# A change to a kernel

A Trainium2 kernel in raw Bass. Each change is traced through the code before it is run; then its result is given, and at the end why.

## The inputs

The reference program's inputs, by name, type and shape:

~~~text
x: float32 [64, 32, 512]
ctx_768: float32 [64, 257, 384]
L0_xattn_Wq: float32 [512, 1024]
L0_xattn_Wk: float32 [384, 1024]
L0_xattn_Wv: float32 [384, 1024]
L0_xattn_Wo: float32 [1024, 512]
L0_xattn_bo: float32 [512]
L0_attn_Wq: float32 [512, 1024]
L0_attn_Wk: float32 [512, 1024]
L0_attn_Wv: float32 [512, 1024]
L0_attn_Wo: float32 [1024, 512]
L0_attn_rel_bias_emb: float32 [32, 16]
L0_ffn_clip_x: float32 [1]
L0_ffn_clip_down: float32 [1]
L0_ffn_w_gate: float32 [1408, 512]
L0_ffn_w_up: float32 [1408, 512]
L0_ffn_w_down: float32 [512, 1408]
~~~

## The kernel

This version passes the check below. Parts that the changes do not touch are left out, as marked.

~~~python
from contextlib import ExitStack
import concourse.bass as bass
import numpy as np
from concourse import mybir
ALU = mybir.AluOpType
ACT = mybir.ActivationFunctionType
F32 = mybir.dt.float32
F32R = mybir.dt.float32r
BF16 = mybir.dt.bfloat16
I32 = mybir.dt.int32
AX_X = mybir.AxisListType.X
P = 128
EPS = 1e-5
RSQRT_SEED = 0x5F3759DF
ROUND = 1.5 * 2.0 ** 23
# ... lines 16 to 18 left out
        self.nc, self.at, self.end, self.where = nc, at, nc.sbuf_usable_end, {}
    def __call__(self, name, shape, dtype):
        size = int(np.prod(shape[1:])) * mybir.dt.size(dtype)
        self.where[name] = self.at
# ... lines 23 to 70 left out
    half, exact = BUCKETS // 2, BUCKETS // 4
# ... lines 72 to 117 left out
def gate_up_units(last=False):
# ... lines 119 to 131 left out
def build_kernel(nc, x, ctx_768, Wq, Wk, Wv, Wo, bo, a_Wq, a_Wk, a_Wv, a_Wo, rel_emb, clip_x, clip_down,
                 w_gate, w_up, w_down, out):
    NB, SQ, D = x.shape
    SK, DC = ctx_768.shape[1:]
    INNER = Wq.shape[1]
    HEADS, DH = 16, 64
    assert INNER == HEADS * DH and SQ == 32 and SK == 2 * P + 1
    TOK = NB * SQ
    TILES = TOK // P
    KD, KC, KI = D // P, DC // P, INNER // P
    SKP = SK + 1
    QSCALE = 1.0 / 8.0
    HID = w_gate.shape[0]
    FC = HID // P
    NCH = TOK // 512
# ... lines 147 to 149 left out
    out_rows = out.rearrange("b s d -> (b s) d")
    x1_dram = out_rows
    ctx = ExitStack()
    with ctx:
        def sem(name):
            return ctx.enter_context(nc.semaphore(name))
# ... lines 156 to 161 left out
        sb = Places(nc, base)
# ... lines 163 to 172 left out
        tiny = sb("tiny", [P, 16], F32)
        clips = sb("clips", [P, 2], F32)
        xmax = sb("xmax", [P, TILES], F32)
        PHASES = sb.at
        GROUP = 4
# ... lines 178 to 182 left out
        MIXED = sb.at
# ... lines 184 to 193 left out
        early = Places(nc, MIXED)
        wq = early("wq", [P, 2, KD, INNER], F32R)
        xnT = early("xnT", [P, 2, KD, GROUP, P], F32R)
        assert early.at <= HEADWORK
        wkT = early("wkT", [P, 2, KI, DC], F32R)
        qT = early("qT", [P, 2, KI, GROUP, P], F32R)
        STAGED = early.at
        assert sb.at <= STAGED
        staged = early("staged", [P, 4, GROUP, 2, HB], F32)
        x_in = early("x_in", [P, GROUP, D], F32)
        x_nrm4 = early("x_nrm4", [P, GROUP, D], F32)
        wk_raw = nc.alloc_sbuf_tensor_at("wk_raw", [P, KC, INNER], F32, offset=STAGED)
        rem_rows = nc.alloc_sbuf_tensor_at("rem_rows", [NB, DC], F32, offset=STAGED + KC * INNER * 4)
        sb = Places(nc, STAGED)
        wv = sb("wv", [P, KC, INNER], F32)
        wo_raw = nc.alloc_sbuf_tensor_at("wo_raw", [P, KI, D], F32, offset=sb.at)
        wo_low = sb("wo_low", [P, KI, D], F32R)
        wo_high = sb("wo_high", [P, KI, D], F32R)
        aT_low = sb("aT_low", [P, KI, P], F32R)
        aT_high = sb("aT_high", [P, KI, P], F32R)
        assert sb.at >= early.where["x_in"]
# ... lines 215 to 217 left out
        assert sb.at >= early.where["x_nrm4"]
        sb.at = max(sb.at, early.at)
# ... lines 220 to 226 left out
        c_raw1 = nc.alloc_sbuf_tensor_at("c_raw1", [P, 2, DC], F32, offset=X_BUFS)
# ... lines 228 to 230 left out
        sb = Places(nc, PHASES)
        KPB = P // BUCKETS
        w2_raw, w2_low, w2_high = {}, {}, {}
        def low_part(name, shape):
            w2_raw[name] = nc.alloc_sbuf_tensor_at(f"w2{name}_raw", shape, F32, offset=sb.at)
# ... lines 236 to 239 left out
        x_in2 = sb("x_in2", [P, GROUP, D], F32)
        high_part("q", [P, KD, INNER])
        for name, shape in (("k", [P, KD, INNER]), ("v", [P, KD, INNER]), ("o", [P, KI, D])):
# ... lines 243 to 249 left out
        spare = Places(nc, sb.where["v2_1"])
        w_stage = nc.alloc_sbuf_tensor_at("w_stage", [P, 2, D], F32, offset=spare.at)
        wd_stage = spare("wd_stage", [P, HID], F32)
        w_nat = nc.alloc_sbuf_tensor_at("w_nat", [P, 2, D], BF16, offset=spare.at)
        wd_nat = spare("wd_nat", [P, HID], BF16)
        w_turned = spare("w_turned", [P, FC, P], BF16)
        aT2 = sb("aT2", [P, 2, KI, P], F32R)
        assert spare.at <= sb.at
        bias = sb("bias", [P, HEADS, SQ], F32)
        x_res2 = sb("x_res2", [P, D], F32)
        assert sb.at == CT0_AT
        xnT2 = sb("xnT2", [P, 2, KD, GROUP, P], F32R)
        mx2 = sb("mx2", [P, GROUP, HEADS], F32)
        sum2 = sb("sum2", [P, HEADS], F32)
# ... lines 264 to 269 stand in the diff
        emb = nc.alloc_sbuf_tensor_at("emb", [P, KPB * HEADS], F32, offset=CT1_AT + P * SQ // KPB * 4)
        xn3_dram = nc.dram_tensor("normed_for_ffn", [GROUPS - 1, P, GROUP * D], F32, kind="Internal").ap()
        wd_dram = nc.dram_tensor("down_turned", [KD, P, HID], BF16, kind="Internal").ap()
        wgu_dram = nc.dram_tensor("gate_up_turned", [FC, P, 2 * KD * P], BF16, kind="Internal").ap()
        x2_all = nc.alloc_sbuf_tensor_at("x2_all", [P, TILES, D], F32, offset=PHASES)
        sb = Places(nc, PHASES)
        xn3_all = sb("xn3_all", [P, TILES, D], F32)
        wguT = sb("wguT", [P, FC, 2, KD, P], BF16)
        wdT = sb("wdT", [P, KD, FC, P], BF16)
        h_all = sb("h_all", [P, NCH, FC, 512], F32)
        xqT = sb("xqT", [P, KD, TOK], BF16)
        hq = [sb(f"hq{i}", [P, FC, 512], BF16) for i in range(2)]
        row = sb("row", [P, D], F32)
        gu_scale = sb("gu_scale", [P, 2 * FC], F32)
        hmax = sb("hmax", [P, NCH, FC], F32)
        sd_wide = sb("sd_wide", [P, KD, P], F32)
        assert sb.at <= CT0_AT + 2 * WIDE * KD * 4 and KD == NCH
        spare = Places(nc, sb.where["hq0"])
        x_stage = spare("x_stage", [P, 4, D], F32)
        xq_nat = spare("xq_nat", [P, 4, D], BF16)
# ... lines 290 to 298 stand in the diff
        s_wq = [sem(f"wq{h}_loaded") for h in range(2)]
        s_wvo = sem("wv_wo_bo_loaded")
        s_xres = sem("x_res_loaded")
        s_ctx = [sem(f"ctx{i}_loaded") for i in range(2)]
        s_out = sem("out_stored")
        s_const = sem("constants_ready")
        s_id16 = sem("bf16_identity_ready")
# ... lines 306 to 312 left out
        s_x2 = sem("x2_loaded")
# ... lines 314 to 317 left out
        s_blocks = sem("blocks_zeroed")
        s_pd = sem("probs_in_blocks")
        s_x3 = sem("x_normed_for_ffn")
        s_raw = sem("gate_up_rows_loaded")
        s_wclamp = sem("gate_up_clamped")
        s_wround = sem("gate_up_rounded")
        s_down_raw = sem("down_rows_loaded")
# ... lines 325 to 331 stand in the diff
        s_seen = sem("bank_seen")
        s_clip = sem("clips_loaded")
        s_step3 = sem("vector_step_ffn")
        s_sig = sem("clip_exponentials")
        s_amax = sem("own_max_ready")
        s_amax_all = sem("max_over_partitions")
        s_wide = sem("down_scales_wide")
        s_o = sem("output_tile_ready")
        s_store = [sem(f"output_stored{m}") for m in range(4)]
        s_gu = sem("gate_up_scales_ready")
        s_hmax = sem("hidden_max_ready")
        s_xin = sem("x_group_loaded")
        s_xp = sem("x_group_normed")
        s_lnp = sem("group_norm_step")
        s_wqhi = sem("wq_high_ready")
        s_wqlo = sem("wq_low_ready")
        s_staged = [sem(f"qk_slot{i}_stored") for i in range(4)]
        s_qraw = sem("qk_tile_loaded")
        s_qhi = sem("qk_high_ready")
# ... lines 351 to 357 left out
        s_ln2 = sem("output_norm_step")
# ... lines 359 to 370 left out
        class Stage:
# ... lines 372 to 378 left out
            def __call__(self, unit, t=0, section="first"):
                places, _, _ = self.sections[section]
                b, n = places[unit]
                return b, self.before(b, t, section, n)
            def before(self, b, t, section, n=0):
                _, per, at = self.sections[section]
                return per[b] * t + (at[b] + n)
        PLAN1 = [("project", project_units(), 0, 1), ("first", cross_units("first"), 0, 1),
                 ("loop", cross_units("loop"), 1, TILES - 2), ("last", cross_units("last"), TILES - 1, 1),
# ... lines 388 to 391 left out
        CHUNKS = (3, 4, 4, 4)
        assert sum(CHUNKS) == FC + KD
# ... lines 394 to 396 left out
        U3 = Stage(U2.end, [("first", x_units() + [(("ROW",), "t0")], 0, 1),
                            ("loop", gate_up_units(), 0, NCH - 1),
                            ("last", gate_up_units(last=True), NCH - 1, 1),
                            ("down", down_units(), 0, 1)])
# ... lines 401 to 406 left out
        def full(eng, place):
            b, n = place
            eng.wait_ge(filled[b], n + 1)
            return bank[b], drained[b]
        def taken(eng, place):
            b, n = place
            eng.wait_ge(drained[b], n + 2)
# ... lines 414 to 602 left out
        def act_high(act, place, out, in_):
            ps, _ = full(act, place)
            nc.scalar.activation(out, in_(ps), ACT.Copy).then_inc(copied[place[0]], 1)
# ... lines 606 to 615 left out
        def act_group_qk(act, s, j):
            wait_slot(act, s, j)
            for c in range(KC):
                ps, free = full(act, project(("QK", s, j, c, 0)))
                nc.scalar.activation(staged[:, j % 4, :, 0, c * P:(c + 1) * P], tokens_of(ps), ACT.Copy).then_inc(free, 1)
        def act_wq_high(act, h):
            half = slice(512 * h, 512 * h + 512)
            act.wait_ge(s_wq[h], 16)
            nc.scalar.activation(wq[:, 0, :, half], wq_raw[:, :, half], ACT.Copy, scale=QSCALE).then_inc(s_wqhi, 1)
# ... lines 625 to 630 left out
        def act_qk_high(act, t, rg):
            act.wait_ge(s_qraw, 16 * t + 16)
            nc.scalar.activation(qk[:, 0, rg, :, :, :].rearrange("p c b (h q) -> p h (c b) q", h=4),
                                 raw[:, :, rg, :].rearrange("p h (a q) -> p h a q", q=SQ), ACT.Copy).then_inc(s_qhi, 1)
        def act_last_key(act, b, batch):
            later = remT[:, :, :, b:]
            one = later[:, :, :, batch:batch + 1] if isinstance(batch, int) else later[:, :, :, bass.ds(batch, 1)]
            nc.scalar.activation(cT[b % 2][:, :, :, 2 * P:SK], one, ACT.Copy).then_inc(s_key, 1)
        def act_last_scalars(act, b, batch):
            later = rem_sum[:, :, b:]
            one = later[:, :, batch:batch + 1] if isinstance(batch, int) else later[:, :, bass.ds(batch, 1)]
            nc.scalar.activation(c_last[:, b % 2, :].rearrange("p (c a) -> p c a", a=1), one, ACT.Copy).then_inc(s_last, 1)
# ... lines 643 to 667 left out
        def act_wo_high(act, h):
            act.wait_ge(s_wvo, 48)
            nc.scalar.activation(wo_high[:, 4 * h:4 * h + 4, :], wo_raw[:, 4 * h:4 * h + 4, :], ACT.Copy).then_inc(s_wohi, 1)
        def act_probs_last(act, t, b, section):
# ... lines 672 to 675 left out
            ps, free = full(act, U1(("PL", b), t, section))
            nc.scalar.activation(p_last[:], ps[:], ACT.Copy).then_inc(free, 1)
# ... lines 678 to 681 left out
        def act_cross_tile(act, t, section):
            begun, more = section != "first", section != "last"
            def exp(b, rg):
                bk, _ = U1(("S", b, rg), t, section)
# ... lines 686 to 688 left out
            def scale(b, rg):
                act.wait_ge(s_rden, 16 * t + (4 * b + rg + 1))
                nc.scalar.activation(probs[b % 2][:, rg, 0:SK], probs[b % 2][:, rg, 0:SK], ACT.Copy,
                                     scale=rden[:, rg:rg + 1]).then_inc(s_scaled, 1)
# ... lines 693 to 741 left out
        def dve_low(dve, place, split, out, high, in_):
            bk, _ = place
# ... lines 744 to 747 left out
        class Chain:
            def __init__(self, dve, done, counter=s_dve):
                self.dve, self.done, self.n, self.counter = dve, done, 0, counter
            def step(self, ins):
                ins.then_inc(self.counter, 1)
                self.n += 1
            def link(self, ins):
                self.step(ins)
                self.dve.wait_ge(self.counter, self.done + self.n)
# ... lines 757 to 763 left out
        def rsqrt_of(ch, stats, ln, tiles):
# ... lines 765 to 767 left out
            mean, spread, var, half, r, y = (ln[:, i, tiles] for i in range(6))
# ... lines 769 to 785 left out
        def dve_group_norm(dve, s, x, out):
            for i in range(GROUP):
                nc.vector.tensor_scalar(out[:, i, :], x[:, i, :], group_ln[:, 0, i:i + 1], group_ln[:, 4, i:i + 1],
                                        ALU.subtract, ALU.mult).then_inc(s_xp, 1)
# ... lines 790 to 795 left out
        def dve_group_qk(dve, s, j):
            wait_slot(dve, s, j)
            for c in range(KC):
                ps, free = full(dve, project(("QK", s, j, c, 1)))
                nc.vector.tensor_copy(staged[:, j % 4, :, 1, c * P:(c + 1) * P], tokens_of(ps)).then_inc(free, 1)
        def dve_wq_low(dve, h):
            half = slice(512 * h, 512 * h + 512)
            dve.wait_ge(s_wqhi, h + 1)
            nc.vector.scalar_tensor_tensor(wq[:, 1, :, half], wq_raw[:, :, half], QSCALE, wq[:, 0, :, half].bitcast(F32),
                                           ALU.mult, ALU.subtract).then_inc(s_wqlo, 1)
# ... lines 806 to 811 left out
        def dve_qk_low(dve, t, rg, section=None):
# ... lines 813 to 866 left out
        def dve_attended(dve, t, b, m, section):
# ... lines 868 to 870 left out
            ps, free = full(dve, U1(("PV", b, m), t, section))
            nc.vector.scalar_tensor_tensor(oT[:, m, :, (b - 1) % 4, :], p_last[:].rearrange("p (s q) -> p s q", q=SQ),
                                           c_last[:, (b - 1) % 2, m:m + 1], ps[:].rearrange("p (s q) -> p s q", q=SQ),
                                           ALU.mult, ALU.add).then_inc(free, 1)
        def dve_x_out(dve, t, section):
            ps, free = full(dve, U1(("WO",), t, section))
            dve.wait_ge(s_xb, t)
            dve.wait_ge(s_out, 16 * t)
            nc.vector.tensor_tensor(x_out[:], ps[:], x_res[:], ALU.add).then_inc(free, 1)
        def dve_cross_tile(dve, t, section):
            begun, more = section != "first", section != "last"
            def row_max(b, rg):
                ps, _ = full(dve, U1(("S", b, rg), t, section))
# ... lines 884 to 887 left out
            def norm(b, rg):
                dve.wait_ge(s_rden, 16 * t + (4 * b + rg + 1))
                nc.vector.tensor_scalar(probs[b % 2][:, rg, 0:SK], probs[b % 2][:, rg, 0:SK], rden[:, rg:rg + 1], None,
                                        ALU.mult).then_inc(s_normed, 1)
# ... lines 892 to 894 left out
            for b in range(4):
# ... lines 896 to 898 left out
                if section == "first" and b == 0:
                    nc.vector.memset(cT[1][:, :, :, SK:SKP].bitcast(F32), 0.0)
                    nc.vector.tensor_tensor(rem_sum[:], remT[:, 0, :, :].bitcast(F32), remT[:, 1, :, :].bitcast(F32),
                                            ALU.add).then_inc(s_remsum, 1)
# ... lines 903 to 959 left out
        def pool_split(pool, t, b, section):
# ... lines 961 to 970 left out
            G = nc.gpsimd
            G.tensor_tensor(flat(c_nat[i][:, 0, :, :]), flat(c_raw[i][:]), zero[:].to_broadcast([P, 2 * DC]),
                            ALU.add).then_inc(s_chi, 1)
# ... lines 974 to 976 left out
        def pool_bias(pool, t):
            pool.wait_ge(s_xres, 16 * t)
            nc.gpsimd.tensor_tensor(x_res[:], x_res[:], bo_all[:], ALU.add).then_inc(s_xb, 1)
# ... lines 980 to 994 left out
        def sp_project_all(sp):
# ... lines 996 to 1029 left out
            sp.dma_start(bo_all[:], bo.rearrange("(a n) -> a n", a=1).to_broadcast([P, D])).then_inc(s_wvo, 16)
            sp.dma_start(x_res[:], rows(x_rows, 0)).then_inc(s_xres, 16)
        def sp_cross_tile(sp, t, section):
# ... lines 1033 to 1049 left out
            if begun:
                sp_x1(sp, t, section)
                sp.dma_start(x_res[:], rows(x_rows, t)).then_inc(s_xres, 16)
# ... lines 1053 to 1059 left out
        def rows(ap, t, ahead=0):
            later = ap[ahead * P:, :]
            return later[t * P:(t + 1) * P, :] if isinstance(t, int) else later[bass.ds(t * P, P), :]
# ... lines 1063 to 1189 left out
        def act_copy(act, place, out):
            ps, free = full(act, place)
            nc.scalar.activation(out, ps[:], ACT.Copy).then_inc(free, 1)
# ... lines 1193 to 1207 left out
        def act_round_weights(act, c):
# ... lines 1209 to 1213 left out
            if c < FC:
                act.wait_ge(s_wclamp, 2 * c + 2)
                nc.scalar.activation(w_nat[:], w_stage[:], ACT.Copy, bias=-ROUND).then_inc(s_wround, 1)
            else:
                act.wait_ge(s_dclamp, c - FC + 1)
                nc.scalar.activation(wd_nat[:], wd_stage[:], ACT.Copy, bias=-ROUND).then_inc(s_wround, 1)
# ... lines 1220 to 1222 left out
        def act_weight(act, name):
            act.wait_ge(s_w2[name], 16)
            for raw_, high in zip(halves(w2_raw[name]), halves(w2_high[name])):
                nc.scalar.activation(high, raw_, ACT.Copy).then_inc(s_whigh, 1)
        def act_self_all(act):
            ps, free = full(act, own(("BIAS",)))
            nc.scalar.activation(bias[:].rearrange("p h k -> p k h"), ps[:].rearrange("p (k h) -> p k h", h=HEADS),
                                 ACT.Copy).then_inc(free, 1)
# ... lines 1231 to 1268 left out
        def dve_self_scores(dve, s, j):
            if (s, j) == (0, 0):
                taken(dve, own(("BIAS",)))
            for par in range(2):
                head = 2 * j + par
                ps, free = full(dve, own(("SC", s, j, par)))
                nc.vector.tensor_tensor(pr2[:, :, head, :], ps[:, 0:GROUP * SQ].rearrange("p (t k) -> p t k", k=SQ),
                                        bias[:, head:head + 1, :].to_broadcast([P, GROUP, SQ]), ALU.add).then_inc(free, 1)
        def dve_self_max(dve, s, i, ch):
            V = nc.vector
            if i == 0:
                for par in range(2):
                    taken(dve, own(("SC", s, 7, par)))
            ch.link(V.tensor_reduce(mx2[:, i, :], pr2[:, i, :, :], AX_X, ALU.max))
# ... lines 1283 to 1285 left out
        def dve_self_probs(dve, s, i, ch):
            V = nc.vector
            dve.wait_ge(s_exp, GROUP * s + i + 1)
            ch.link(V.tensor_reduce(sum2[:], pr2[:, i, :, :], AX_X, ALU.add))
            ch.link(V.reciprocal(sum2[:], sum2[:]))
            ch.link(V.tensor_tensor(pr2[:, i, :, :], pr2[:, i, :, :],
                                    sum2[:].rearrange("p (h a) -> p h a", a=1).to_broadcast([P, HEADS, SQ]), ALU.mult))
            if s + i == 0:
                dve.wait_ge(s_blocks, 2)
            else:
                for n in range(2):
                    full(dve, own(("A2",) + ((s, i - 1) if i else (s - 1, 3)) + (n,)))
            for b in range(4):
                r = slice(SQ * b, SQ * b + SQ)
# ... lines 1300 to 1304 left out
        def dve_self_out(dve, s, i, ch2):
            V = nc.vector
            t = GROUP * s + i
            ps, free = full(dve, own(("WO2", s, i)))
            dve.wait_ge(s_xres, 16 * t + 16 * (TILES + 1))
            if t == 0:
                dve.wait_ge(s_out, 16 * (TILES + 1))
            if s and i == 0:
                dve.wait_ge(s_x3st, 16 * s)
            V.tensor_tensor(x_out4[:, i, :], ps[:], x_res2[:], ALU.add).then_inc(free, 1)
            taken(dve, own(("WO2", s, i)))
            ch2.step(V.bn_stats(out_stats[:, i, :], x_out4[:, i, :]))
# ... lines 1317 to 1322 stand in the diff
            for i in range(tiles.start, tiles.stop):
                t = GROUP * s + i
                dst = xn3_all[:, t, :] if last else x_out4[:, i, :]
                if not last:
                    dve.wait_ge(s_out, 16 * t + 16 * (TILES + 2))
                V.tensor_scalar(dst, x_out4[:, i, :], out_ln[:, 0, i:i + 1], out_ln[:, 4, i:i + 1], ALU.subtract,
                                ALU.mult).then_inc(s_x3, 1)
            for i in range(tiles.start, tiles.stop):
                t = GROUP * s + i
                dst = xn3_all[:, t, :] if last else x_out4[:, i, :]
                dve.wait_ge(s_x3, t + 1)
                ch2.step(V.tensor_reduce(xmax[:, t:t + 1], dst, AX_X, ALU.max, apply_absolute_value=True))
        def clamp(data, inverse, out, link):
            V = nc.vector
            link(V.tensor_scalar(data, data, inverse, 127.0, ALU.mult, ALU.min))
            return V.tensor_scalar(out, data, -128.0, ROUND, ALU.max, ALU.add)
        def clamp_rounded(data):
            return nc.vector.tensor_scalar(data, data, ROUND + 127.0, ROUND - 128.0, ALU.min, ALU.max)
        def dve_gate_up_weights(dve, c, ch):
            V = nc.vector
            if c >= FC:
                n = c - FC
                dve.wait_ge(s_down_raw, 16 * n + 16)
                ch.link(V.tensor_reduce(wrow[:, 0:1], wd_stage[:], AX_X, ALU.max, apply_absolute_value=True))
                ch.link(V.tensor_scalar(wrow[:, 2:3], wrow[:, 0:1], 1.0 / 127.0, None, ALU.mult))
                ch.step(V.tensor_scalar(down_scale[:, n:n + 1], wrow[:, 2:3], 1.0, None, ALU.mult))
                ch.link(V.reciprocal(wrow[:, 4:5], wrow[:, 2:3]))
                clamp(wd_stage[:], wrow[:, 4:5], wd_stage[:], ch.link).then_inc(s_dclamp, 1)
                return
            dve.wait_ge(s_raw, 32 * c + 32)
            ch.link(V.tensor_reduce(wrow[:, 0:2], w_stage[:], AX_X, ALU.max, apply_absolute_value=True))
            ch.link(V.tensor_scalar(wrow[:, 2:4], wrow[:, 0:2], 1.0 / 127.0, None, ALU.mult))
            ch.step(V.tensor_scalar(gu_wscale[:, :, c:c + 1], wrow[:, 2:4].rearrange("p (w a) -> p w a", a=1), 1.0,
                                    None, ALU.mult))
            ch.link(V.reciprocal(wrow[:, 4:6], wrow[:, 2:4]))
            for w in range(2):
                clamp(w_stage[:, w, :], wrow[:, 4 + w:5 + w], w_stage[:, w, :], ch.link).then_inc(s_wclamp, 1)
        def bf16_blocks(ps, width):
            return ps[:].bitcast(BF16)[:, 0:width].rearrange("p (k n) -> p k n", n=P)
        def dve_turned(dve, c):
            if c:
                dve.wait_ge(s_wgu, 16 * c)
            units = [("GUT", c)] if c < FC else [("DT", c - FC, part) for part in range(2)]
            for part, unit in enumerate(units):
                ps, free = full(dve, own(unit))
                k = FC - 8 if part else 8
                nc.vector.tensor_scalar(w_turned[:, 8 * part:8 * part + k, :], bf16_blocks(ps, 2 * D)[:, 0:k, :], 1.0, None,
                                        ALU.mult).then_inc(free, 1)
# ... lines 1371 to 1375 left out
        def dve_self_all(dve):
            ch, ch2 = Chain(dve, 0, s_dve), Chain(dve, 0, s_ln2)
            for s in range(GROUPS):
                more = s < GROUPS - 1
                for j in range(8):
                    if j:
                        dve_self_scores(dve, s, j - 1)
                    if j == 0 and s:
                        dve_out_rsqrt(dve, slice(0, GROUP), ch2)
                        dve_out_norm(dve, s - 1, slice(0, GROUP), ch2)
# ... lines 1386 to 1410 left out
                dve_self_out(dve, s, 0, ch2)
                dve_self_attended(dve, s, 1)
                dve_self_probs(dve, s, 2, ch)
                dve_self_out(dve, s, 1, ch2)
                if not more:
                    dve_out_rsqrt(dve, slice(0, 2), ch2)
                dve_self_attended(dve, s, 2)
                if more:
                    dve_self_x(dve, s + 1)
                dve_self_probs(dve, s, 3, ch)
                dve_self_out(dve, s, 2, ch2)
                dve_self_attended(dve, s, 3)
                if not more:
                    dve_out_norm(dve, s, slice(0, 2), ch2)
# ... lines 1425 to 1431 stand in the diff
            sp.dma_start(x_in2[:], x1_dram[s * WIDE:(s + 1) * WIDE, :].rearrange("(t p) d -> p t d", p=P)).then_inc(s_xin, 16)
        def load_chunk(sp, c):
            if c >= FC:
                sp.dma_start(wd_stage[:], rows(w_down, c - FC)).then_inc(s_down_raw, 16)
                return
            for w, src in enumerate((w_gate, w_up)):
                sp.dma_start(w_stage[:, w, :], rows(src, c)).then_inc(s_raw, 16)
        def store_turned(sp, c):
            if c < FC:
                taken(sp, own(("GUT", c)))
                sp.dma_start(wgu_dram[c], w_turned[:, 0:2 * KD, :].rearrange("p k n -> p (k n)")).then_inc(s_wgu, 16)
            else:
                for part in range(2):
                    taken(sp, own(("DT", c - FC, part)))
                sp.dma_start(wd_dram[c - FC], w_turned[:].rearrange("p k n -> p (k n)")).then_inc(s_wgu, 16)
        def sp_self_all(sp):
            load_chunk(sp, 0)
            full(sp, own(("BIAS",)))
            load_w2(sp, "v")
            load_w2(sp, "o")
            for s in range(GROUPS):
                more = s < GROUPS - 1
                if more:
                    for i in range(GROUP):
                        full(sp, own(("XT", s, i)))
                    sp.wait_ge(s_out, 16 * (GROUP * (s + 2) + 1))
                    load_x1_group(sp, s + 1)
                sp.dma_start(x_res2[:], rows(x1_dram, GROUP * s)).then_inc(s_xres, 16)
                if s:
                    sp.wait_ge(s_x3, GROUP * s)
                    sp.wait_ge(s_ln2, (GROUP + 18 + GROUP) * s)
                    sp.dma_start(xn3_dram[s - 1], x_out4[:].rearrange("p t d -> p (t d)")).then_inc(s_x3st, 16)
                first = sum(CHUNKS[:s])
                for c in range(first, first + CHUNKS[s]):
                    if c + 1 < first + CHUNKS[s]:
# ... lines 1467 to 1469 left out
                for i in range(GROUP):
                    t = GROUP * s + i
                    taken(sp, own(("WO2", s, i)))
                    sp.dma_start(rows(x1_dram, t), x_out4[:, i, :]).then_inc(s_out, 16)
                    if i < GROUP - 1:
                        sp.dma_start(x_res2[:], rows(x1_dram, t + 1)).then_inc(s_xres, 16)
                    if not more and i == 0:
                        sp.wait_ge(s_wgu, 16 * (FC + KD))
                        sp.dma_start(wdT[:].rearrange("p c k n -> p c (k n)"), wd_dram.rearrange("c p n -> p c n")).then_inc(s_wguback, 16)
                        sp.dma_start(wguT[:].rearrange("p c w k n -> p c (w k n)"), wgu_dram.rearrange("c p n -> p c n")).then_inc(s_wguback, 16)
                        sp.wait_ge(s_x3st, 16 * (GROUPS - 1))
                        sp.dma_start(xn3_all[:, 0:GROUP * (GROUPS - 1), :].rearrange("p (s t) d -> p s (t d)", t=GROUP),
# ... lines 1482 to 1488 stand in the diff
            pe.wait_ge(s_xround, 2 * turn + (half + 1))
            ps, done = empty(pe, U3(("XQ", half), n, section))
            for k in range(KD):
                for t in range(2):
                    m = pe.transpose(bf16_blocks(ps, 2 * D)[:, 2 * k + t, :], xq_nat[:, 2 * half + t, k * P:(k + 1) * P],
                                     ident16[:])
            m.then_inc(done, 1)
        def pe_gate_up(pe, n, section):
            for b in ("q0", "q1"):
                pe.wait_ge(drained[b], U3.before(b, n, section, 1))
            for i in range(FC):
                for w in range(2):
                    ps, done = empty(pe, U3(("GU"[w], i), n, section))
                    for k in range(KD):
# ... lines 1503 to 1510 stand in the diff
            for c in range(KD):
                m = pe.matmul(ps[:, c * P:(c + 1) * P], sd_wide[:, c, :], ident[:], start=True, stop=True)
            m.then_inc(done, 1)
            pe.wait_ge(s_wguback, 32)
            for half in range(2):
                pe_x(pe, half, 0, "first", 0)
            with pe.Fori(0, NCH - 1) as n:
                pe_gate_up(pe, n, "loop")
            pe_gate_up(pe, NCH - 1, "last")
            for n in range(NCH):
                banks = [empty(pe, U3(("DN", n, m), 0, "down")) for m in range(4)]
# ... lines 1522 to 1538 stand in the diff
            later = xn3_all[:, 2 * half:, :]
            act.wait_ge(s_xround, 2 * turn + (half - 1))
            act.sem_inc(s_seen, 1)
# ... lines 1542 to 1548 stand in the diff
            ps, free = full(act, U3(("XQ", half), n, section))
            act.sem_inc(s_seen, 1)
            first_token = turn * 512
            later = xqT[:, :, 256 * half:]
            dst = later[:, :, 0:256] if isinstance(turn, int) else later[:, :, bass.ds(first_token, 256)]
            nc.scalar.activation(dst, bf16_blocks(ps, 2 * D).rearrange("p (k t) n -> p k (t n)", t=2),
                                 ACT.Copy).then_inc(free, 1)
        def act_gate_up(act, n, section):
            for i in range(FC):
                empty(act, U3(("U", i), n, section))
# ... lines 1559 to 1600 stand in the diff
                return h_all[:, bass.ds(n, 1), i:i + 1, :].rearrange("p a b n -> p (a b n)")
            def h_max(i, count=2):
                taken(dve, U3(("U", i), n, section))
                first = i + 1 - count
                return V.tensor_reduce(hmax[:, bass.ds(n, 1), first:i + 1],
                                       h_all[:, bass.ds(n, 1), first:i + 1, :], AX_X, ALU.max, apply_absolute_value=True)
            for i in range(FC):
                taken(dve, U3(("G", i), n, section))
# ... lines 1609 to 1622 stand in the diff
            ch = Chain(dve, 0, s_step3)
            V.tensor_reduce(tiny[:, 4:5], xmax[:], AX_X, ALU.max).then_inc(s_amax, 1)
            V.tensor_copy(sd_wide[:], down_scale[:].rearrange("p (c a) -> p c a", a=1).to_broadcast([P, KD, P])).then_inc(s_wide, 1)
            dve.wait_ge(s_sig, 1)
            ch.link(V.tensor_scalar(tiny[:, 2:4], tiny[:, 0:2], 1.0, None, ALU.add))
            ch.link(V.reciprocal(tiny[:, 2:4], tiny[:, 2:4]))
            dve.wait_ge(s_amax_all, 1)
# ... lines 1630 to 1637 stand in the diff
            assert ch.n == BEFORE_LOOP3
            with dve.Fori(0, NCH - 1) as n:
                dve_gate_up(dve, n, "loop")
            dve_gate_up(dve, NCH - 1, "last")
            ch = Chain(dve, BEFORE_LOOP3, s_step3)
            dve.wait_ge(s_hmax, NCH)
            V.tensor_reduce(tiny[:, 8:9], hmax[:].rearrange("p a b -> p (a b)"), AX_X, ALU.max).then_inc(s_amax, 1)
# ... lines 1645 to 1694 stand in the diff
        @block.sync
        def _(sp):
            sp_project_all(sp)
            sp_cross_tile(sp, 0, "first")
            with sp.Fori(1, TILES - 1) as t:
                sp_cross_tile(sp, t, "loop")
            sp_cross_tile(sp, TILES - 1, "last")
            sp.wait_ge(s_blocks, 1)
            for i in range(KPB):
                sp.dma_start(emb[BUCKETS * i:BUCKETS * (i + 1), HEADS * i:HEADS * (i + 1)], rel_emb).then_inc(s_emb, 16)
# ... lines 1705 to 1708 left out
        def _(pool):
            G = nc.gpsimd
            G.memset(ident[:], 0.0).then_inc(s_pool, 1)
            G.memset(zero[:], 0.0).then_inc(s_const, 1)
            pool.wait_ge(s_pool, 1)
            G.affine_select(out=ident[:], in_=ident[:], compare_op=ALU.not_equal, fill=1.0, base=0,
                            pattern=[[-1, P]], channel_multiplier=1).then_inc(s_const, 1)
            pool.wait_ge(s_const, 2)
            pool_cross_tile(pool, 0, "first")
            with pool.Fori(1, TILES - 1) as t:
                pool_cross_tile(pool, t, "loop")
            pool_cross_tile(pool, TILES - 1, "last")
            full(pool, U1(("S", 3, 3), TILES - 1, "last"))
            G.memset(emb[:], 0.0).then_inc(s_blocks, 1)
            pool_bias(pool, TILES)
            full(pool, U1(("WO",), TILES, "tail"))
            G.memset(pd2[:], 0.0).then_inc(s_blocks, 1)
            pool_ffn(pool)
        @block.tensor
        def _(pe):
# ... lines 1729 to 1732 left out
            pe_cross_tile(pe, 0, "first")
            with pe.Fori(1, TILES - 1) as t:
                pe_cross_tile(pe, t, "loop")
            pe_cross_tile(pe, TILES - 1, "last")
# ... lines 1737 to 1740 left out
        def _(act):
            act_project_all(act)
            act_cross_tile(act, 0, "first")
            with act.Fori(1, TILES - 1) as t:
                act_cross_tile(act, t, "loop")
            act_cross_tile(act, TILES - 1, "last")
# ... lines 1747 to 1750 left out
        def _(dve):
# ... lines 1752 to 1755 left out
            dve_cross_tile(dve, 0, "first")
            with dve.Fori(1, TILES - 1) as t:
                dve_cross_tile(dve, t, "loop")
            dve_cross_tile(dve, TILES - 1, "last")
# ... lines 1760 to 1781 left out
~~~

## The check

Each version is built for the chip and then run in the instruction-level simulator with its race detector on. The run must end, and the outputs must be finite and agree with the reference within bounds. A version can fail by a data race, a semaphore race, a deadlock, NaN or inf, wrong values, a read of memory that it has not written, or a refusal by the build. The simulator fills memory that was never written with NaN and refuses most reads of bytes that still belong to an earlier tile. The race detector takes semaphore waits and drains, with what follows from them, as order. Queue order serves between TensorE's matmuls and transposes, except in the row-tile case below; on another engine it does not order a compute instruction's write after an earlier compute instruction's read, whatever the distance. It also counts as data races, when nothing orders them, two engines on one PSUM bank and 32-partition quadrant, reads included; two matmuls from different row tiles of one tiling mode into one bank and quadrant; and two Pool instructions in which different Q7 cores both read or both write the same 16 partitions, the cores being counted from each operand's start partition. A wait on an engine's compute instruction covers its earlier compute instructions. Most reads of SBUF or PSUM bytes last written under another tensor's name are refused, padding included.

## Change 1, to the kernel above

~~~diff
--- before.py
+++ after.py
@@ -264,6 +264,7 @@
         wrow = sb("wrow", [P, 8], F32)
         out_stats = sb("out_stats", [P, GROUP, 6], F32)
         out_ln = sb("out_ln", [P, 6, GROUP], F32)
+        last_stats = sb("last_stats", [P, 2], F32)
         gu_wscale = sb("gu_wscale", [P, 2, FC], F32)
         down_scale = sb("down_scale", [P, NCH], F32)
         chosen = nc.alloc_sbuf_tensor_at("chosen", [P, SQ // KPB, P], F32, offset=CT1_AT)
@@ -290,9 +291,10 @@
         assert spare.at <= sb.where["row"]
         spare = Places(nc, X_BUFS)
         silu = [spare(f"silu{i}", [P, 512], F32) for i in range(4)]
+        hq += [nc.alloc_sbuf_tensor_at(f"hq{i}", [P, FC, 512], BF16, offset=sb.where["h_all"] + (i - 2) * FC * 1024)
+               for i in range(2, NCH)]
         spare = Places(nc, sb.where["xqT"])
-        y_sb = [spare(f"y_sb{i}", [P, D], F32) for i in range(4)]
-        o_sb = [spare(f"o_sb{i}", [P, D], F32) for i in range(4)]
+        y_sb = [[spare(f"y_sb{i}_{m}", [P, D], F32) for m in range(4)] for i in range(2)]
         s_wk = sem("wk_loaded")
         s_rem = sem("last_keys_loaded")
         s_last = sem("last_key_scalars")
@@ -325,7 +327,8 @@
         s_dclamp = sem("down_clamped_above")
         s_xclamp = sem("x_clamped")
         s_xround = sem("x_rounded")
-        s_hclamp = sem("hidden_clamped")
+        s_hneg = sem("hidden_rounded_unclamped")
+        s_x1 = sem("first_x_step")
         s_hscaled = sem("hidden_scaled")
         s_xscaled = sem("x_scaled")
         s_hround = sem("hidden_rounded")
@@ -1317,6 +1320,19 @@
         def dve_out_rsqrt(dve, tiles, ch2):
             dve.wait_ge(s_ln2, ch2.n)
             rsqrt_of(ch2, out_stats, out_ln, tiles)
+        def dve_last_rsqrt(dve, ch2):
+            V = nc.vector
+            i = GROUP - 1
+            mean, y, r, negative = (out_ln[:, k, i:i + 1] for k in (0, 5, 4, 3))
+            dve.wait_ge(s_ln2, ch2.n)
+            ch2.link(V.bn_aggr(last_stats[:, 0:2], out_stats[:, i, :]))
+            ch2.step(V.tensor_scalar(mean, last_stats[:, 0:1], 1.0, None, ALU.mult))
+            ch2.link(V.tensor_scalar(y, last_stats[:, 1:2], EPS, None, ALU.add))
+            ch2.step(V.tensor_scalar(negative, y, -0.5, None, ALU.mult))
+            ch2.link(V.tensor_scalar(r.bitcast(I32), y.bitcast(I32), -0.5, float(RSQRT_SEED), ALU.mult, ALU.add))
+            for _ in range(3):
+                ch2.link(V.scalar_tensor_tensor(y, r, negative, r, ALU.mult, ALU.mult))
+                ch2.link(V.scalar_tensor_tensor(r, y, 1.5, r, ALU.add, ALU.mult))
         def dve_out_norm(dve, s, tiles, ch2):
             V = nc.vector
             last = s == GROUPS - 1
@@ -1425,7 +1441,7 @@
                     dve_out_rsqrt(dve, slice(2, 3), ch2)
                 dve_self_out(dve, s, 3, ch2)
                 if not more:
-                    dve_out_rsqrt(dve, slice(3, 4), ch2)
+                    dve_last_rsqrt(dve, ch2)
                     dve_out_norm(dve, s, slice(2, 4), ch2)
             dve.wait_ge(s_ln2, ch2.n)
         def load_x1_group(sp, s):
@@ -1482,7 +1498,9 @@
                                      xn3_dram.rearrange("s p n -> p s n")).then_inc(s_x3back, 16)
                 if more:
                     load_chunk(sp, first + CHUNKS[s])
-        PIECES = ((0, 2), (2, 5), (5, 8), (8, FC))
+        PIECES = ((0, 1), (1, 3), (3, 5), (5, 8), (8, FC))
+        def on_scalar(n, p):
+            return n >= 2 and p >= 3
         def tokens(half):
             return slice(2 * half, 2 * half + 2)
         def pe_x(pe, half, n, section, turn):
@@ -1503,8 +1521,8 @@
                         m = pe.matmul(ps[:], wguT[:, i, w, k, :], xqT[:, k, bass.ds(n * 512, 512)],
                                       start=k == 0, stop=k == KD - 1)
                     m.then_inc(done, 1)
-                if i in (8, 10) and section == "loop":
-                    pe_x(pe, i // 2 - 4, n, section, n + 1)
+                if i in (6, 8) and section == "loop":
+                    pe_x(pe, i // 2 - 3, n, section, n + 1)
         def pe_ffn(pe):
             pe.wait_ge(s_wide, 1)
             ps, done = empty(pe, U3(("ROW",), 0, "first"))
@@ -1522,17 +1540,17 @@
                 def products(m, chunks):
                     ps, done = banks[m]
                     for i in chunks:
-                        out_ = pe.matmul(ps[:], hq[n % 2][:, i, m * P:(m + 1) * P], wdT[:, :, i, :], start=i == 0,
+                        out_ = pe.matmul(ps[:], hq[n][:, i, m * P:(m + 1) * P], wdT[:, :, i, :], start=i == 0,
                                          stop=i == FC - 1)
                     if chunks[-1] == FC - 1:
                         out_.then_inc(done, 1)
                 if n < 2:
                     for p, (i0, i1) in enumerate(PIECES):
-                        pe.wait_ge(s_hround, 4 * n + p + 1)
+                        pe.wait_ge(s_hround, len(PIECES) * n + p + 1)
                         for m in range(4):
                             products(m, range(i0, i1))
                 else:
-                    pe.wait_ge(s_hround, 4 * n + 4)
+                    pe.wait_ge(s_hround, len(PIECES) * (n + 1))
                     for m in range(4):
                         products(m, range(FC))
         def act_x_scale(act, half, turn):
@@ -1542,7 +1560,7 @@
             nc.scalar.activation(x_stage[:, tokens(half), :], later[:, bass.ds(4 * turn, 2), :], ACT.Copy,
                                  scale=tiny[:, 7:8], bias=ROUND).then_inc(s_xscaled, 1)
         def act_x_round(act, half, turn):
-            act.wait_ge(s_xclamp, 2 * turn + (half + 1))
+            act.wait_ge(s_xclamp, 2 * turn + (half - 1))
             nc.scalar.activation(xq_nat[:, tokens(half), :], x_stage[:, tokens(half), :], ACT.Copy,
                                  bias=-ROUND).then_inc(s_xround, 1)
         def act_x_take(act, half, n, section, turn):
@@ -1559,42 +1577,54 @@
                 ps, free = full(act, U3(("G", i), n, section))
                 nc.scalar.activation(silu[i % 4][:], ps[:], ACT.Silu, scale=gu_scale[:, i:i + 1]).then_inc(free, 1)
                 if section == "loop":
-                    if i in (1, 3):
+                    if i in (0, 2):
                         act_x_scale(act, i // 2, n + 1)
-                    if i in (6, 8):
-                        act_x_round(act, i // 2 - 3, n + 1)
-                    if i == 9:
-                        act_x_take(act, 0, n, section, n + 1)
-            if section == "loop":
-                act_x_take(act, 1, n, section, n + 1)
+                    if i in (4, 6):
+                        act_x_round(act, i // 2 - 2, n + 1)
+                    if i in (7, 9):
+                        act_x_take(act, i // 2 - 3, n, section, n + 1)
         def act_ffn(act):
             act.wait_ge(s_clip, 32)
             nc.scalar.activation(tiny[:, 0:2], clips[:], ACT.Exp, scale=-1.0).then_inc(s_sig, 1)
             act_copy(act, U3(("ROW",), 0, "first"), row[:])
             act.wait_ge(s_x3back, 16)
+            act.wait_ge(s_step3, INPUT_SCALE_AT)
+            late = tokens(1)
+            nc.scalar.activation(x_stage[:, late, :], xn3_all[:, late, :], ACT.Copy, scale=tiny[:, 7:8],
+                                 bias=ROUND).then_inc(s_x1, 1)
+            act.wait_ge(s_x1, 1)
+            nc.scalar.activation(xq_nat[:, late, :], x_stage[:, late, :], ACT.Copy, bias=-ROUND).then_inc(s_x1, 1)
+            act_x_take(act, 1, 0, "first", 0)
+            act.wait_ge(s_gu, 1)
             act.wait_ge(s_out, 16 + 32 * TILES)
-            for half in range(2):
-                act_x_round(act, half, 0)
-            for half in range(2):
-                act_x_take(act, half, 0, "first", 0)
-            act.wait_ge(s_gu, 1)
             with act.Fori(0, NCH - 1) as n:
                 act_gate_up(act, n, "loop")
             act_gate_up(act, NCH - 1, "last")
             act.wait_ge(s_step3, HIDDEN_SCALE_AT)
             for n in range(NCH):
                 for p, (i0, i1) in enumerate(PIECES):
-                    if p < 2:
-                        data = h_all[:, n, PIECES[p + 2][0]:PIECES[p + 2][1], :]
+                    if (n, p) != (0, 0):
+                        data = h_all[:, n, i0:i1, :]
                         nc.scalar.activation(data, data, ACT.Copy, scale=tiny[:, 11:12], bias=ROUND).then_inc(s_hscaled, 1)
-                    act.wait_ge(s_hclamp, 4 * n + p + 1)
-                    if n >= 2 and p == 0:
-                        full(act, U3(("DN", n - 2, 3), 0, "down"))
-                    nc.scalar.activation(hq[n % 2][:, i0:i1, :], h_all[:, n, i0:i1, :], ACT.Copy,
-                                         bias=-ROUND).then_inc(s_hround, 1)
-        def dve_x(dve, half, ch):
-            data = xn3_all[:, 2 * half:2 * half + 2, :]
-            clamp(data, tiny[:, 7:8], x_stage[:, tokens(half), :], ch.link).then_inc(s_xclamp, 1)
+                for p, (i0, i1) in enumerate(PIECES):
+                    if on_scalar(n, p):
+                        act.wait_ge(s_hscaled, len(PIECES) * n + p)
+                        act.wait_ge(s_hround, len(PIECES))
+                        nc.scalar.activation(hq[n][:, i0:i1, :], h_all[:, n, i0:i1, :], ACT.Copy,
+                                             bias=-ROUND).then_inc(s_hneg, 1)
+        def rounded_to_bf16(out, data, link):
+            V = nc.vector
+            link(V.tensor_scalar(out, data, -ROUND, 127.0, ALU.add, ALU.min))
+            return V.tensor_scalar(out, out, -128.0, None, ALU.max)
+        def dve_first_x(dve, ch):
+            V = nc.vector
+            early, late = tokens(0), tokens(1)
+            ch.link(V.tensor_scalar(x_stage[:, early, :], xn3_all[:, early, :], tiny[:, 7:8], ROUND, ALU.mult, ALU.add))
+            rounded_to_bf16(xq_nat[:, early, :], x_stage[:, early, :], ch.link).then_inc(s_xround, 1)
+            dve.wait_ge(s_x1, 2)
+            V.tensor_scalar(xq_nat[:, late, :], xq_nat[:, late, :], 127.0, -128.0, ALU.min, ALU.max).then_inc(s_xround, 1)
+            ps, free = full(dve, U3(("XQ", 0), 0, "first"))
+            V.tensor_copy(xqT[:, :, 0:256], bf16_blocks(ps, 2 * D).rearrange("p (k t) n -> p k (t n)", t=2)).then_inc(free, 1)
         def dve_gate_up(dve, n, section):
             V = nc.vector
             def h_of(i):
@@ -1609,14 +1639,17 @@
                 ps, free = full(dve, U3(("U", i), n, section))
                 V.scalar_tensor_tensor(h_of(i), ps[:], gu_scale[:, FC + i:FC + i + 1], silu[i % 4][:], ALU.mult,
                                        ALU.mult).then_inc(free, 1)
-                if i and i % 2 == 0:
+                if i and section == "last":
+                    h_max(i - 1, 1)
+                elif i and i % 2 == 0:
                     h_max(i - 1)
-                if i in (4, 6) and section == "loop":
-                    half = i // 2 - 2
+                if i in (2, 4) and section == "loop":
+                    half = i // 2 - 1
                     dve.wait_ge(s_xscaled, 2 * n + (half + 1))
                     clamp_rounded(x_stage[:, tokens(half), :]).then_inc(s_xclamp, 1)
             h_max(FC - 1, 1).then_inc(s_hmax, 1)
-        BEFORE_LOOP3 = 6
+        INPUT_SCALE_AT = 4
+        BEFORE_LOOP3 = INPUT_SCALE_AT + 2
         HIDDEN_SCALE_AT = BEFORE_LOOP3 + 2
         def dve_ffn(dve):
             V = nc.vector
@@ -1630,8 +1663,8 @@
             ch.link(V.tensor_scalar(tiny[:, 6:7], tiny[:, 5:6], tiny[:, 2:3], 1.0 / 127.0, ALU.mult, ALU.mult))
             ch.link(V.reciprocal(tiny[:, 7:8], tiny[:, 6:7]))
             dve.wait_ge(s_x3back, 16)
-            for half in range(2):
-                dve_x(dve, half, ch)
+            assert ch.n == INPUT_SCALE_AT
+            dve_first_x(dve, ch)
             V.tensor_scalar(gu_scale[:], gu_wscale[:].rearrange("p w c -> p (w c)"), tiny[:, 6:7], None,
                             ALU.mult).then_inc(s_gu, 1)
             dve.wait_ge(s_gu, 1)
@@ -1645,50 +1678,63 @@
             dve.wait_ge(s_amax_all, 2)
             ch.link(V.tensor_scalar(tiny[:, 10:11], tiny[:, 9:10], tiny[:, 3:4], 1.0 / 127.0, ALU.mult, ALU.mult))
             ch.link(V.reciprocal(tiny[:, 11:12], tiny[:, 10:11]))
-            def outputs(k):
+            def pieces(c):
+                for p, (i0, i1) in enumerate(PIECES):
+                    data, out = h_all[:, c, i0:i1, :], hq[c][:, i0:i1, :]
+                    if on_scalar(c, p):
+                        dve.wait_ge(s_hneg, 2 * (c - 2) + p - 2)
+                        V.tensor_scalar(out, out, 127.0, -128.0, ALU.min, ALU.max).then_inc(s_hround, 1)
+                        continue
+                    if (c, p) == (0, 0):
+                        ch.link(V.tensor_scalar(data, data, tiny[:, 11:12], ROUND, ALU.mult, ALU.add))
+                    else:
+                        dve.wait_ge(s_hscaled, len(PIECES) * c + p)
+                    rounded_to_bf16(out, data, ch.link).then_inc(s_hround, 1)
+            def scaled(k, m):
+                ps, free = full(dve, U3(("DN", k, m), 0, "down"))
+                if k >= 2:
+                    dve.wait_ge(s_store[m], 16 * (k - 1))
+                V.tensor_tensor(y_sb[k % 2][m][:], ps[:], row[:], ALU.mult).then_inc(free, 1)
+            def summed(k, m):
+                y = y_sb[k % 2][m]
+                taken(dve, U3(("DN", k, m), 0, "down"))
+                V.tensor_tensor(y[:], y[:], x2_all[:, 4 * k + m, :], ALU.add).then_inc(s_o, 1)
+            pieces(0)
+            taken(dve, U3(("ROW",), 0, "first"))
+            ch.link(V.tensor_scalar(row[:], row[:], tiny[:, 10:11], None, ALU.mult))
+            pieces(1)
+            for m in range(4):
+                scaled(0, m)
+            dve.wait_ge(s_x2, 16)
+            for m in range(4):
+                summed(0, m)
+            pieces(2)
+            for m in range(4):
+                scaled(1, m)
+            pieces(3)
+            for m in range(4):
+                summed(1, m)
+            for k in (2, 3):
                 for m in range(4):
-                    ps, free = full(dve, U3(("DN", k, m), 0, "down"))
-                    if k:
-                        dve.wait_ge(s_o, 4 * (k - 1) + m + 1)
-                    V.tensor_tensor(y_sb[m][:], ps[:], row[:], ALU.mult).then_inc(free, 1)
-            for c in range(NCH):
-                for p, (i0, i1) in enumerate(PIECES):
-                    data = h_all[:, c, i0:i1, :]
-                    if p < 2:
-                        clamp(data, tiny[:, 11:12], data, ch.link).then_inc(s_hclamp, 1)
-                    else:
-                        dve.wait_ge(s_hscaled, 2 * c + p - 1)
-                        clamp_rounded(data).then_inc(s_hclamp, 1)
-                if c == 0:
-                    taken(dve, U3(("ROW",), 0, "first"))
-                    ch.link(V.tensor_scalar(row[:], row[:], tiny[:, 10:11], None, ALU.mult))
-                else:
-                    outputs(c - 1)
-            outputs(NCH - 1)
+                    scaled(k, m)
+                    if m:
+                        summed(k, m - 1)
+                summed(k, 3)
         def pool_ffn(pool):
             G = nc.gpsimd
             pool.wait_ge(s_amax, 1)
             G.partition_all_reduce(tiny[:, 5:6], tiny[:, 4:5], P, bass.bass_isa.ReduceOp.max).then_inc(s_amax_all, 1)
             pool.wait_ge(s_amax, 2)
             G.partition_all_reduce(tiny[:, 9:10], tiny[:, 8:9], P, bass.bass_isa.ReduceOp.max).then_inc(s_amax_all, 1)
-            pool.wait_ge(s_x2, 16)
-            for k in range(NCH):
-                for m in range(4):
-                    taken(pool, U3(("DN", k, m), 0, "down"))
-                    if k:
-                        pool.wait_ge(s_store[m], 16 * k)
-                    if 4 * k + m:
-                        pool.wait_ge(s_o, 4 * k + m)
-                    G.tensor_tensor(o_sb[m][:], y_sb[m][:], x2_all[:, 4 * k + m, :], ALU.add).then_inc(s_o, 1)
         def sp_ffn(sp):
             sp.wait_ge(s_out, 16 + 32 * TILES)
             sp.wait_ge(s_xscaled, 2 * (NCH - 1))
-            sp.wait_ge(s_xclamp, 2)
+            sp.wait_ge(s_xround, 2)
             sp.dma_start(x2_all[:], x1_dram.rearrange("(t p) d -> p t d", p=P)).then_inc(s_x2, 16)
             for k in range(NCH):
                 for m in range(4):
                     sp.wait_ge(s_o, 4 * k + m + 1)
-                    sp.dma_start(rows(out_rows, 4 * k + m), o_sb[m][:]).then_inc(s_store[m], 16)
+                    sp.dma_start(rows(out_rows, 4 * k + m), y_sb[k % 2][m][:]).then_inc(s_store[m], 16)
             for m in range(4):
                 sp.wait_ge(s_store[m], 16 * NCH)
         block = ctx.enter_context(nc.Block())
~~~

### Trace

1. Hunks in order.
- `last_stats` [P,2] F32 is added.
- `hq[2]`, `hq[3]` are placed over `h_all`. `y_sb` becomes 2x4 tiles and `o_sb` goes.
- `s_hclamp` becomes `s_hneg`, and `s_x1` is new.
- `dve_last_rsqrt` replaces the last-tile `dve_out_rsqrt`.
- `PIECES` has five entries, and `on_scalar` is new.
- `pe_x` moves to i=6,8.
- PE reads `hq[n]` and waits in multiples of five.
- `act_x_round` waits one turn lower; the ACT slots in the gate/up loop move.
- `act_ffn` and `dve_first_x` split the first x group; `s_out` is waited later.
- ACT scales nearly all hidden pieces and rounds four of them.
- `h_max` runs singly in "last"; the DVE x clamps move.
- DVE takes over the residual add from Pool; SP stores from `y_sb`.

2. Sizes. KD == NCH, and CHUNKS sums to 15. The bf16 view and `FC - 8` fit KD=4, FC=11, TILES=16, TOK=2048. `last_stats` holds 8 bytes after `out_ln`; growth is small. Eight `y_sb` tiles take 8x2048 = 16384 B, exactly `xqT` (4x2048x2). `hq[2]` covers `h_all` bytes 0..11263 and `hq[3]` covers 11264..22527. Chunk 0 of `h_all` is 11x512x4 = 22528 B, so both lie inside chunk 0 only.

3. Last rsqrt. `bn_aggr` is linked, then the mean is stepped. y=var+eps is linked, `negative` is stepped, and the seed is linked; its wait covers `negative` too. Newton is (r·neg)·r, then (y+1.5)·r, each linked. r is index 4 and mean index 0, which `dve_out_norm` reads. Does the changed count break SP's `(GROUP + 18 + GROUP) * s`? Its largest value is 78 at s=3, reached by groups 0 to 2, before the new function runs. It holds.

4. First x group. s_step3 counts 2 after the sigmoids and 4 after `reciprocal(tiny[:, 7:8])`; the assert matches INPUT_SCALE_AT=4. ACT waits for 4 and `s_x3back`, writes late `x_stage` (s_x1=1), waits, and writes late `xq_nat` (s_x1=2). DVE links twice (5, 6 = BEFORE_LOOP3), raises s_xround to 1, waits s_x1≥2, clamps late and raises it to 2. ACT's part does not depend on s_xround before that, so there is no cycle. PE then fills XQ0 and XQ1; DVE takes the first, ACT the second. The two copies write disjoint columns of `xqT`.

5. Does rounding before clamping change values? x·scale+ROUND then −ROUND gives the integer. bf16 is exact through 256, and anything beyond is still outside [−128,127] and gets clamped. Results equal the old order.

6. Is moving `act.wait_ge(s_out, 16 + 32 * TILES)` below the first x work harmful? It protects a buffer still being stored, `x_out4`, whose placement is left out. `silu` sits at X_BUFS and is first written after the wait. The old DVE wrote `x_stage` without that wait, but old `xq_nat` and `xqT` writes came after it. On the printed lines no overlap of these with `x_out4` is shown; this remains a modest doubt. Phase-two PE and DVE users of the region end before s_step3=4, because DVE took the last WO2 first.

7. Loop trip n=0. ACT scale half 0 waits s_xround≥1, half 1 waits ≥2; both follow the old readers of `x_stage`, ACT's own late read included through s_x1. DVE at i=2,4 waits s_xscaled 1,2 and raises s_xclamp to 1,2. ACT round at i=4,6 waits 2·1+half−1 = 1,2. PE after i=6 waits s_xround 3, after i=8 it waits 4. ACT takes after silu 7 and 9. Trip n=2: clamp 5,6; rounds 7,8. ACT's XQ1 wait for turn 0 also covers PE's reads for XQ0, so overwriting early `xq_nat` is safe. No wait depends on a later item: round 1 at i=6 needs DVE at i=4, which needs silu 4 and scale 1 at i=2.

8. s_xround is raised by DVE then ACT. ACT's third increment follows s_xclamp=1, which is after both DVE increments in DVE order. That is ordered. `x2_all` load waits s_xscaled 6 and s_xround 2; the latter covers DVE's early read and, through s_x1, ACT's late read of `xn3_all`.

9. `h_max` in "last" covers 0..9 singly, each after `taken`, and then 10 closes with s_hmax. In the loop, pairs at i=2..10 cover 0..9. All columns are written.

10. Hidden pieces. ACT's s_hscaled after (n,p) is 5n+p; DVE waits exactly that. s_hneg runs 1,2,3,4 for (2,3),(2,4),(3,3),(3,4), and 2(c−2)+p−2 gives the same. Is `hq[2]` written over data still being read? ACT waits s_hround≥5, so all of `pieces(0)` has finished, and its s_hscaled wait covers its own scaling. DVE's reads of chunk 0 are each closed by a link before `pieces(2)`. Nothing reads `h_all[:,0]` afterwards. `hq0`/`hq1` overlay `x_stage` and `xq_nat`; DVE has by then passed the final G taken and U full waits, which cover ACT and PE.

11. Down outputs. PE waits 1..5, 6..10, 15, 20. DVE issues pieces 0 and 1 before `scaled(0)`, pieces 2 before `scaled(1)`, and pieces 3 before `scaled(2)`. `pieces(2)` needs only ACT, so even four shared DN banks give no cycle. `summed` waits for `scaled` through `taken`, and s_o runs 1..16 in SP's order. `row` is linked before use. `y_sb` overlays `xqT`, whose PE reads precede DN.

12. Store reuse. `scaled(2, m)` waits s_store[m]≥16, yet stores for k=0 and k=1 may both be in flight on it; the old Pool wait allowed only one. The Trainium skill, page "DMA: Bandwidth & Descriptors", says that such a shared count may fill from the later DMA. Would the checker object? `dve_out_norm` waits `16 * t + 16 * (TILES + 2)` on `s_out` while SP has issued the stores of t+1 to t+3 with no wait between, and that version passes. That is evidence that the detector orders increments of one issuing queue. At run time k=0's store is issued long before: `pieces(2)` and `scaled(1)` lie between. The hazard on silicon remains; in the check it is only possible.

13. Weighing. Counts, overlays and rounding all agree. The riskiest new access is the write of `y_sb[0][m]` at k=2, covered by `dve.wait_ge(s_store[m], 16 * (k - 1))`. The leading possible fault is a semaphore race there, then a race from the moved `s_out` wait. A pass is the likelier forecast.

Verdict before the run: it passes the check (chance of passing: 75 in 100).

### Result

The version failed with a semaphore race.

~~~text
SemaphoreRace: SP (I-691) increments semaphore 174:output_stored0 from 16 to 32 and is not ordered after DVE (I-12049)'s wait for it >= 16, which can be met by SP (I-683) (incremented it to 16) and also by this update: on hardware the wait may pass after either.
~~~

## Trying a fix

Step 12 of the trace found it: SP's I-691, the k=1 store of tile 0, takes `output_stored0` from 16 to 32 unordered after `scaled(2, 0)`'s wait for 16, DVE's I-12049. The wait must precede the `s_o` increment that releases that store, so it belongs in `summed`.

~~~diff
--- before.py
+++ after.py
@@ -1693,9 +1693,9 @@
             def scaled(k, m):
                 ps, free = full(dve, U3(("DN", k, m), 0, "down"))
-                if k >= 2:
-                    dve.wait_ge(s_store[m], 16 * (k - 1))
                 V.tensor_tensor(y_sb[k % 2][m][:], ps[:], row[:], ALU.mult).then_inc(free, 1)
             def summed(k, m):
                 y = y_sb[k % 2][m]
+                if k in (1, 2):
+                    dve.wait_ge(s_store[m], 16 * k)
                 taken(dve, U3(("DN", k, m), 0, "down"))
                 V.tensor_tensor(y[:], y[:], x2_all[:, 4 * k + m, :], ALU.add).then_inc(s_o, 1)
~~~

`summed(1, m)` waits for 16 and `summed(2, m)` for 32 before the `s_o` increment that releases the next store on that semaphore. Both waits precede the overwrites in `scaled(2, m)` and `scaled(3, m)`. Store k-1 depends only on an earlier `summed`, so no cycle arises. Counts and space stay unchanged. The final SP wait still takes all 64. A hidden fault in the last two chunks or in wrong values remains the main risk. Chance of passing: 90 in 100.

The patched version passed the check.

The run confirms that waiting in `summed` closes the race; nothing was run on a chip. It cures the fault but gives up the overlap of stores k=0 and k=1, and of k=1 and k=2, for each m. "The wait must precede the `s_o` increment" is too strong: an SP wait on `s_store[m]` before the later store would also order it. The run tested the two edits together only.

## Why change 1 failed

The rule behind the message: a later increment that could also meet a wait has to be ordered after it, or after the increments it counted. Before the change, Pool waited `16 * k` before the add that released store k. On a chip (not run), the DMA page of the Trainium skill lets the later store's engine completions fill the count, so DVE could overwrite `y_sb[0][0]` while its store still reads it.

The trace in hindsight. Step 12 reached the right line and cited the right rule, then discounted it. It took the passing `s_out` wait in `dve_out_norm` as evidence "that the detector orders increments of one issuing queue". The message contradicts this: both increments are SP's. Step 12 also said that SP issues the later `s_out` stores "with no wait between", but `taken(sp, own(("WO2", s, i)))` stands before each. What orders that wait is not settled by the printed lines, so it proved nothing about `s_store`.

The long gap since k=0's store was argued from timing, which is no order. Following `s_o` would have shown that `summed(1, m)` releases store k=1 ahead of the wait in `scaled(2, m)`.

Step 13 called that wait the cover for the new write. It named the fault that came, yet forecast a pass. Its second doubt, the moved `s_out` wait, is untouched by the repair, and the patched version passed with it.

To carry over. When a change lets two DMAs be in flight on one semaphore, check for every intermediate wait that the next DMA's issue depends on that wait having passed, or on the increments that it counts. Issue from one queue does not supply this order.
